# A change to a kernel

A Trainium2 kernel in Tile for eight cores. Each change is traced through the code before it is run; then its result is given, and at the end why.

## The inputs

From the reference program:

~~~python
kernel_name = 'mk_cond_seq_d1_seqx_r2_bbc130'
~~~

The reference program's inputs, by name, type and shape, before any split over the cores:

~~~text
x: bfloat16 [2, 2048, 512]
cond_1024: bfloat16 [2, 512]
L0_cond_Wq: bfloat16 [512, 512]
L0_cond_bq: bfloat16 [512]
L0_cond_Wk: bfloat16 [512, 512]
L0_cond_bk: bfloat16 [512]
L0_cond_Wv: bfloat16 [512, 512]
L0_cond_bv: bfloat16 [512]
L0_cond_Wo: bfloat16 [512, 512]
L0_cond_bo: bfloat16 [512]
L0_cond_W1: bfloat16 [512, 1024]
L0_cond_b1: bfloat16 [1024]
L0_cond_W2: bfloat16 [1024, 512]
L0_cond_b2: bfloat16 [512]
L0_cond_Wada: bfloat16 [512, 3072]
L0_cond_bada: bfloat16 [3072]
~~~

## The kernel

This version passes the check below.

~~~python
from concourse import mybir
import concourse.bass as bass
from concourse.masks import make_identity
BF = mybir.dt.bfloat16
F32 = mybir.dt.float32
AF = mybir.ActivationFunctionType
OP = mybir.AluOpType
PE = mybir.EngineType.PE
ACT = mybir.EngineType.Activation
GROUPS = [list(range(8))]
D, L, FF = 512, 2048, 1024
EPS = 1e-6
SCALE = 32 ** -0.5
SHIFT = 80.0
SUM_MIN, SUM_MAX = 1e-31, 1e33
def input_shard_spec():
    hp = ("core_b", "hbm")
    return {
        "x": ("core_a", None, None),
        "L0_cond_Wada": (None, ("core_a", "core_b", "hbm")),
        "L0_cond_bada": (("core_a", "core_b", "hbm"),),
        "L0_cond_Wq": (None, hp),
        "L0_cond_Wk": (None, hp),
        "L0_cond_Wv": (None, hp),
        "L0_cond_bq": (hp,),
        "L0_cond_bk": (hp,),
        "L0_cond_bv": (hp,),
    }
def kernel(tc, ins, outs):
    nc = tc.nc
    x, cond = ins["x"], ins["cond_1024"]
    W = {k: ins["L0_cond_" + k] for k in
         ("Wq", "bq", "Wk", "bk", "Wv", "bv", "Wo", "bo", "W1", "b1", "W2", "b2", "Wada", "bada")}
    out = outs[0]
    pid = nc.partition_id()
    with tc.sbuf_pool(name="const", bufs=1) as cp, tc.sbuf_pool(name="work", bufs=2) as wp, \
            tc.psum_pool(name="ps", bufs=1) as ps, tc.manual_schedule():
        nc.scalar.preload_act_table_set("natural_log_exp_and_others")
        ident = cp.tile([128, 128], BF, name="ident")
        make_identity(nc, ident[:])
        bsel = nc.vector.partition_id() // 4
        xg = [cp.tile([128, 2, 2, 512], BF, name=f"xg{g}") for g in range(4)]
        rowa = cp.tile([16, 128], BF, name="rowa")
        rowb = cp.tile([16, 128], BF, name="rowb")
        wada = cp.tile([128, 4, 384], BF, name="wada")
        wqkv = cp.tile([128, 3, 4, 128], BF, name="wqkv")
        wo = cp.tile([128, 4, 512], BF, name="wo")
        w1 = cp.tile([128, 4, 1024], BF, name="w1")
        w2 = cp.tile([128, 8, 512], BF, name="w2")
        bvb = cp.tile([128, 128], BF, name="bvb")
        brow = cp.tile([128, 2, 512], BF, name="brow")
        xown = cp.tile([128, 4, 512], BF, name="xown")
        xv = x[0].rearrange("(i b m a t) d -> a b i t m d", b=2, m=2, a=2, t=2)
        def ldx(g, t, eng):
            eng.dma_start(out=xg[g][:, t], in_=xv[g // 2, g % 2, :, t])
        def row(v):
            return v.rearrange("(k p) -> k p", p=128)
        nc.scalar.dma_start(out=rowa[0:8, :], in_=cond.rearrange("b (k p) -> (b k) p", p=128))
        nc.scalar.dma_start(out=rowa[8:11, :], in_=row(W["bada"][:]))
        nc.sync.dma_start(out=wada[:], in_=W["Wada"][:, :].rearrange("(k p) d -> p k d", p=128))
        ldx(0, 0, nc.sync)
        ldx(0, 1, nc.sync)
        def ldw(i):
            return nc.sync.dma_start(out=wqkv[:, i], in_=W[("Wq", "Wk", "Wv")[i]][:, :].rearrange("(k p) d -> p k d", p=128))
        ldw(1)
        ldw(0)
        nc.scalar.dma_start(out=rowb[0:1, :], in_=row(W["bq"][:]))
        nc.scalar.dma_start(out=rowb[1:2, :], in_=row(W["bk"][:]))
        nc.scalar.dma_start(out=rowb[2:10, :], in_=row(W["b1"][:]))
        def late_loads():
            first = ldw(2)
            nc.sync.dma_start(out=bvb[:], in_=W["bv"][:].rearrange("(o d) -> o d", o=1).broadcast_to([128, 128]))
            for g in (1, 2, 3):
                for t in range(2):
                    ldx(g, t, nc.sync)
            nc.sync.dma_start(out=wo[:], in_=W["Wo"][:, :].rearrange("(k p) d -> p k d", p=128))
            nc.sync.dma_start(out=w1[:], in_=W["W1"][:, :].rearrange("(k p) d -> p k d", p=128))
            nc.sync.dma_start(out=w2[:], in_=W["W2"][:, :].rearrange("(k p) d -> p k d", p=128))
            for i, src in enumerate((W["bo"][:], W["b2"][:])):
                nc.sync.dma_start(out=brow[:, i, :], in_=src.rearrange("(o d) -> o d", o=1).broadcast_to([128, 512]))
            nc.sync.dma_start(
                out=xown[:],
                in_=x[0].rearrange("(j h p) d -> p h j d", j=4, p=128)[:, :, bass.ds(pid % 4, 1), :].rearrange("p h j d -> p h (j d)"))
            return first
        zeros = cp.tile([128, 512], BF, name="zeros")
        nc.vector.memset(zeros[:], 0.0)
        ones = cp.tile([128, 128], BF, name="ones")
        nc.vector.memset(ones[:], 1.0)
        mhalf = cp.tile([128, 4], F32, name="mhalf")
        nc.gpsimd.memset(mhalf[:], -0.5)
        QT = cp.tile([128, 4, 512], BF, name="QT")
        KT = cp.tile([128, 2048], BF, name="KT")
        VO = cp.tile([128, 16, 4, 64], BF, name="VO")
        nc.gpsimd.memset(VO[:].rearrange("p t h e -> p (t h) e")[:, :, 32:64], 1.0)
        Q2 = [cp.tile([128, 2, 512], BF, name=f"Q2_{h}") for h in range(2)]
        K2 = [cp.tile([128, 2048], BF, name=f"K2_{h}") for h in range(2)]
        nc.vector.memset(Q2[0][:], 0.0)
        nc.vector.memset(K2[0][:], 0.0)
        tail = []
        def mtile(name, shape=(128, 512), dt=F32):
            tag = "m"
            if tail:
                tail[0] += 1
                tag = "mS"[tail[0] % 2]
            return ps.tile(list(shape), dt, name=name, tag=tag, bufs=2)
        ada = cp.tile([128, 24], F32, name="ada")
        cols = cp.tile([128, 10], F32, name="cols")
        sc = cp.tile([128, 4, 2], BF, name="sc")
        ca = cp.tile([128, 11], F32, name="ca")
        every = cp.tile([128, 8, 6], F32, name="every")
        def cond1(during):
            pt = mtile("pt", dt=BF)
            nc.tensor.transpose(pt[:, 0:11], rowa[0:11, :], ident[0:11, 0:11])
            nc.vector.tensor_copy(out=ca[:], in_=pt[:, 0:11])
            sg = cp.tile([128, 8], F32, name="sg")
            nc.scalar.activation(out=sg[:], in_=ca[:, 0:8], func=AF.Exp, scale=-1.0)
            during()
            nc.vector.tensor_scalar_add(sg[:], sg[:], 1.0)
            nc.vector.reciprocal(out=sg[:], in_=sg[:])
            nc.vector.tensor_tensor(out=sc[:].rearrange("p k b -> p b k"), in0=sg[:].rearrange("p (b k) -> p b k", b=2),
                                    in1=ca[:, 0:8].rearrange("p (b k) -> p b k", b=2), op=OP.mult)
        def cond2():
            p = mtile("pa", (128, 3, 2))
            for m in range(3):
                for k in range(4):
                    nc.tensor.matmul(p[:, m, :], lhsT=wada[:, k, 128 * m:128 * m + 128], rhs=sc[:, k, :], start=(k == 0), stop=(k == 3))
            mine = cp.tile([128, 2, 3], F32, name="mine")
            made = nc.vector.tensor_tensor(out=mine[:].rearrange("p b m -> p m b"), in0=p[:],
                                           in1=ca[:, 8:11].unsqueeze(2).broadcast_to([128, 3, 2]), op=OP.add)
            with tc.collective(replica_groups=GROUPS, shared_outs=[every[:]], sems=1) as cc:
                (recv,) = cc.sems
                inc = cc.remote_dma_broadcast_einops(every[:], mine[:].rearrange("p b m -> p (b m)"), remote_sem=recv, repeat="R p f -> S p R f")
                cc.wait_inc(recv, inc, acquire=[every[:]])
            clear1()
            first = late_loads()
            tc.add_manual_dep(first.ins, made.ins.name, mybir.DependencyInfo(mybir.DependencyClass.Sync, mybir.DependencyReason.DATA),
                              reason="the bulk loads stay behind the small exchange")
        def cond3():
            pt = mtile("pt2", dt=BF)
            nc.tensor.transpose(pt[:, 0:10], rowb[0:10, :], ident[0:10, 0:10])
            nc.vector.tensor_copy(out=cols[:], in_=pt[:, 0:10])
        def cond4():
            nc.vector.tensor_copy(out=ada[:].rearrange("p (r m) -> p r m", r=8), in_=every[:, :, bass.ds(bsel * 3, 3)])
        wqs = cp.tile([128, 3, 4, 128], BF, name="wqs")
        qkb = cp.tile([128, 2], F32, name="qkb")
        vb = cp.tile([128, 128], F32, name="vb")
        sh = cp.tile([128, 4], BF, name="sh")
        s1 = cp.tile([128, 4], F32, name="s1")
        def qkv_weights():
            nc.vector.tensor_scalar_add(s1[:], ada[:, 4:8], 1.0)
            nc.vector.tensor_copy(out=sh[:], in_=ada[:, 0:4])
            for k in range(4):
                nc.vector.tensor_scalar(out=wqs[:, 0:2, k, :], in0=wqkv[:, 0:2, k, :], scalar1=s1[:, k:k + 1], scalar2=None, op0=OP.mult)
            p = mtile("pb")
            for i in range(2):
                for k in range(4):
                    nc.tensor.matmul(p[:, i:i + 1], lhsT=wqkv[:, i, k, :], rhs=sh[:, k:k + 1], start=(k == 0), stop=(k == 3))
            nc.vector.tensor_tensor(out=qkb[:], in0=p[:, 0:2], in1=cols[:, 0:2], op=OP.add)
        def v_weights(p):
            for k in range(4):
                nc.vector.tensor_scalar(out=wqs[:, 2, k, :], in0=wqkv[:, 2, k, :], scalar1=s1[:, k:k + 1], scalar2=None, op0=OP.mult)
            shb = cp.tile([128, 4, 128], BF, name="shb")
            nc.vector.tensor_copy(out=shb[:], in_=sh[:].unsqueeze(2).broadcast_to([128, 4, 128]))
            for k in range(4):
                nc.tensor.matmul(p[:, 0:128], lhsT=shb[:, k, :], rhs=wqkv[:, 2, k, :], start=(k == 0), stop=(k == 3))
        def rstd_act(mv, rs):
            n = rs.shape[1]
            lv = wp.tile([128, 4], F32, name="lv")
            nc.scalar.activation(out=lv[:, 0:n], in_=mv[:, :, 1], func=AF.Ln, bias=EPS)
            nc.scalar.activation(out=rs, in_=lv[:, 0:n], func=AF.Exp, scale=-0.5)
        def rstd_pool(mv, rs, R=slice(0, 128)):
            n = rs.shape[1]
            ve = wp.tile([128, 4], F32, name="ve")
            nc.vector.tensor_scalar_add(ve[R, 0:n], mv[:, :, 1], EPS)
            nc.gpsimd.tensor_tensor(out=rs, in0=ve[R, 0:n], in1=mhalf[R, 0:n], op=OP.pow)
        def neg_mean(mv, rs, nm):
            nc.vector.scalar_tensor_tensor(out=nm, in0=mv[:, :, 0], scalar=-1.0, in1=rs, op0=OP.mult, op1=OP.mult)
        xns, hTs, stat = {}, {}, {}
        def ln1_bn(g, hf, t):
            xf = xg[g][:].rearrange("p a b d -> p (a b) d")
            if t == 0:
                stat[g, hf] = [wp.tile([128, 2, 6], F32, name="st"), wp.tile([128, 2, 2], F32, name="mv"), wp.tile([128, 2], F32, name="rs")]
            nc.vector.bn_stats(out=stat[g, hf][0][:, t, :], in_=xf[:, 2 * hf + t, :])
        def ln1_rs(g, hf):
            st, mv, rs = stat[g, hf]
            for t in range(2):
                nc.vector.bn_aggr(out=mv[:, t, :], in_=st[:, t, :])
            (rstd_act if g < 2 else rstd_pool)(mv, rs[:])
        def ln1_stats(g, hf):
            for t in range(2):
                ln1_bn(g, hf, t)
            ln1_rs(g, hf)
        def ln1_first(g):
            ln1_stats(g, 0)
            ln1_bn(g, 1, 0)
            if g > 1:
                ln1_bn(g, 1, 1)
                ln1_rs(g, 1)
            ln1_xn(g, 0)
            if g == 1:
                ln1_bn(g, 1, 1)
                ln1_rs(g, 1)
        def ln1_xn(g, hf):
            if g not in xns:
                xns[g] = wp.tile([128, 4, 512], BF, name="xn")
            xn = xns[g]
            xf = xg[g][:].rearrange("p a b d -> p (a b) d")
            _, mv, rs = stat.pop((g, hf))
            nm = wp.tile([128, 2], F32, name="nm")
            neg_mean(mv, rs[:], nm[:])
            for t in range(2):
                o, x_ = xn[:, 2 * hf + t, :], xf[:, 2 * hf + t, :]
                if True:
                    eng = nc.gpsimd if (g > 0 and t == 1 and (g, hf) != (1, 1)) else nc.vector
                    eng.tensor_scalar(out=o, in0=x_, scalar1=rs[:, t:t + 1], scalar2=nm[:, t:t + 1], op0=OP.mult, op1=OP.add)
        def tr1(g, t):
            if t == 0:
                hTs[g] = wp.tile([128, 4, 512], BF, name="hT", bufs=2)
            hT, xn = hTs[g], xns[g]
            p = ps.tile([128, 4, 128], BF, name="ptr0", tag="S", bufs=2) if g == 0 else mtile("ptr", (128, 4, 128), BF)
            for k in range(4):
                nc.tensor.transpose(p[:, k, :], xn[:, t, 128 * k:128 * k + 128], ident[:])
            if g < 3:
                nc.scalar.copy(out=hT[:, :, 128 * t:128 * t + 128], in_=p[:])
            else:
                nc.vector.tensor_copy(out=hT[:, :, 128 * t:128 * t + 128], in_=p[:])
        def bank():
            bank.n += 1
            return ps.tile([128, 512], F32, name=f"acc{bank.n % 2}")
        bank.n = 0
        def big(name):
            return ps.tile([128, 2, 512], F32, name=name, tag="S", bufs=2)
        def kq_mm(g, i):
            p = bank()
            for k in range(4):
                nc.tensor.matmul(p[:], lhsT=wqs[:, i, k, :], rhs=hTs[g][:, k, :], start=(k == 0), stop=(k == 3))
            return p
        def bias_add(eng, out, p, col):
            if eng is nc.scalar:
                eng.activation(out=out, in_=p, func=AF.Identity, bias=col)
            else:
                eng.tensor_scalar(out=out, in0=p, scalar1=col, scalar2=None, op0=OP.add)
        def proj_k(g, eng):
            p = kq_mm(g, 1)
            kc = slice(512 * g, 512 * g + 512)
            bias_add(eng, KT[:, kc], p[:], qkb[:, 1:2])
            for j in range(2):
                nc.gpsimd.tensor_copy(out=K2[0][64 * j:64 * j + 32, kc], in_=KT[0:32, kc])
        def proj_q(g, eng, direct=False):
            a, b = g // 2, g % 2
            qc = slice(256 * b, 256 * b + 256)
            p = kq_mm(g, 0)[:].rearrange("p (t c) -> p t c", t=2)
            if direct:
                for j in range(2):
                    bias_add(eng, Q2[0][64 * j:64 * j + 32, a, qc], p[0:32, j, :], qkb[0:32, 0:1])
            bias_add(eng, QT[:, 2 * a:2 * a + 2, qc], p, qkb[:, 0:1])
            if not direct:
                for j in range(2):
                    nc.gpsimd.tensor_copy(out=Q2[0][64 * j:64 * j + 32, a, qc], in_=QT[0:32, 2 * a + j, qc])
        def proj_v(g, p):
            pv = p.rearrange("p (t e) -> p t e", t=4)
            for t in range(4):
                for k in range(4):
                    nc.tensor.matmul(pv[:, t, :], lhsT=hTs[g][:, k, 128 * t:128 * t + 128], rhs=wqs[:, 2, k, :], start=(k == 0), stop=(k == 3))
        def add_v(g, p):
            nc.vector.tensor_tensor(out=VO[:, 4 * g:4 * g + 4, :, 0:32], in0=p.rearrange("p (t h e) -> p t h e", t=4, h=4),
                                    in1=vb[:].rearrange("p (h e) -> p h e", h=4).unsqueeze(1).broadcast_to([128, 4, 4, 32]), op=OP.add)
        def clear1():
            nc.gpsimd.memset(Q2[1][:], 0.0)
            nc.gpsimd.memset(K2[1][:], 0.0)
        def replicate(h):
            for j in range(2):
                for a in range(2):
                    nc.sync.dma_start(out=Q2[h % 2][64 * j:64 * j + 32, a, :], in_=QT[32 * h:32 * h + 32, 2 * a + j, :])
                nc.sync.dma_start(out=K2[h % 2][64 * j:64 * j + 32, :], in_=KT[32 * h:32 * h + 32, :])
        b1c = cp.tile([128, 8], F32, name="b1c")
        b2r = cp.tile([128, 512], F32, name="b2r")
        xres = cp.tile([128, 4, 512], F32, name="xres")
        gm = cp.tile([128, 2, 512], BF, name="gm")
        def late():
            s2 = cp.tile([128, 4], F32, name="s2")
            sh2 = cp.tile([128, 4], BF, name="sh2")
            nc.vector.tensor_scalar_add(s2[:], ada[:, 16:20], 1.0)
            nc.vector.tensor_copy(out=sh2[:], in_=ada[:, 12:16])
            dgs = []
            for n, c0 in enumerate((8, 20)):
                dg = wp.tile([128, 4, 128], BF, name="dg", bufs=2)
                for m in range(4):
                    nc.vector.tensor_scalar(out=dg[:, m, :], in0=ident[:], scalar1=ada[:, c0 + m:c0 + m + 1], scalar2=None, op0=OP.mult)
                dgs.append(dg)
            yield "d", 2
            yield "lock"
            for n, dg in enumerate(dgs):
                p = mtile("pg")
                nc.tensor.matmul(p[:], lhsT=ones[:], rhs=dg[:].rearrange("p a b -> p (a b)"), start=True, stop=True)
                nc.vector.tensor_copy(out=gm[:, n, :], in_=p[:])
                yield 512
            for k in range(4):
                nc.vector.tensor_tensor(out=wo[:, k, :], in0=wo[:, k, :], in1=gm[:, 0, :], op=OP.mult)
            bor = cp.tile([128, 512], F32, name="bor")
            nc.gpsimd.tensor_tensor(out=bor[:], in0=brow[:, 0, :], in1=gm[:, 0, :], op=OP.mult)
            for c in range(4):
                nc.gpsimd.tensor_tensor(out=xres[:, c, :], in0=xown[:, c, :], in1=bor[:], op=OP.add)
            nc.gpsimd.tensor_tensor(out=b2r[:], in0=brow[:, 1, :], in1=gm[:, 1, :], op=OP.mult)
            for k in range(8):
                nc.gpsimd.tensor_tensor(out=w2[:, k, :], in0=w2[:, k, :], in1=gm[:, 1, :], op=OP.mult)
            p = mtile("pb1")
            for m in range(8):
                for k in range(4):
                    nc.tensor.matmul(p[:, m:m + 1], lhsT=w1[:, k, 128 * m:128 * m + 128], rhs=sh2[:, k:k + 1], start=(k == 0), stop=(k == 3))
                if m % 2:
                    yield 512
            nc.vector.tensor_tensor(out=b1c[:], in0=p[:, 0:8], in1=cols[:, 2:10], op=OP.add)
            for k in range(4):
                nc.vector.tensor_scalar(out=w1[:, k, :], in0=w1[:, k, :], scalar1=s2[:, k:k + 1], scalar2=None, op0=OP.mult)
            yield "unlock", 2
        def q_cols(h, part, j, c0, c1):
            q = Q2[h % 2][64 * j:64 * j + 64]
            if h < 3:
                return q[:, part, c0:c1]
            return q.rearrange("p a (m i) -> p a m i", m=4)[:, :, :, 64 * part:64 * part + 64]
        def s_unit(h, part, segs):
            s = ps.tile([128, 2, 512], F32, name="S", bufs=2)
            for kt, c0, c1, off in segs:
                for j in range(2):
                    for c in range(2):
                        o = s[64 * c:64 * c + 64, j, off:off + c1 - c0]
                        if h == 3:
                            o = o.rearrange("p (a m i) -> p a m i", a=2, m=4)
                        nc.tensor.matmul(o, lhsT=K2[h % 2][64 * j:64 * j + 64, 128 * kt + 64 * c:128 * kt + 64 * c + 64],
                                         rhs=q_cols(h, part, j, c0, c1), start=True, stop=True, skip_group_check=True)
            p = wp.tile([128, 2, 512], BF, name="P", bufs=8)
            nc.scalar.activation(out=p[:], in_=s[:], func=AF.Exp, scale=SCALE, bias=-SHIFT)
            return p
        acc = {}
        def av_unit(h, part, segs, p):
            if (h, part) not in acc:
                acc[h, part] = [bank(), bank()]
            o = acc[h, part]
            for kt, c0, c1, off in segs:
                for r in range(2):
                    for j in range(2):
                        nc.tensor.matmul(o[r][64 * j:64 * j + 64, c0:c1], lhsT=VO[64 * r:64 * r + 64, kt, h, :],
                                         rhs=p[64 * r:64 * r + 64, j, off:off + c1 - c0],
                                         start=(kt == 0), stop=False, skip_group_check=True)
        heads = {}
        lo = cp.tile([128, 16], F32, name="lo")
        hi = cp.tile([128, 16], F32, name="hi")
        nc.gpsimd.memset(lo[:], 1.0)
        nc.gpsimd.memset(hi[:], 1.0)
        pick = cp.tile([128, 128], BF, name="pick")
        nc.gpsimd.memset(pick[:], 0.0)
        for j in range(2):
            nc.gpsimd.memset(pick[64 * j + 32:64 * j + 64, :], 1.0)
        def bad_rows(o, R):
            bad = cp.tile([128, 2, 16], BF, name="bad")
            nc.vector.tensor_scalar(out=bad[:, 0, :], in0=lo[:], scalar1=SUM_MIN, scalar2=None, op0=OP.is_lt)
            nc.vector.tensor_scalar(out=bad[:, 1, :], in0=hi[:], scalar1=SUM_MAX, scalar2=None, op0=OP.is_gt)
            p = mtile("pbad")
            nc.tensor.matmul(p[:, 0:32], lhsT=pick[:], rhs=bad[:].rearrange("p a b -> p (a b)"), start=True, stop=True)
            nc.vector.tensor_reduce(out=o, in_=p[R, 0:32], op=OP.max, axis=mybir.AxisListType.X)
        def normalize(h, part):
            o = acc.pop((h, part))
            if h not in heads:
                heads[h] = wp.tile([128, 4, 128], BF, name="A")
            A = heads[h]
            t0 = wp.tile([128, 512], F32, name="t0", bufs=1)
            t1 = wp.tile([128, 512], F32, name="t1", bufs=1)
            if (h, part) == (3, 1):
                nc.scalar.copy(out=t0[:], in_=o[0][:])
            else:
                nc.vector.tensor_copy(out=t0[:], in_=o[0][:])
            nc.vector.tensor_tensor(out=t1[:], in0=o[1][:], in1=t0[:], op=OP.add)
            zt = wp.tile([128, 16, 32], F32, name="zt", bufs=1)
            nc.vector.transpose(zt[:].rearrange("p a b -> p (a b)"), t1[:])
            rc = wp.tile([128, 16], F32, name="rc", bufs=1)
            nc.vector.tensor_scalar(out=rc[:], in0=zt[:, :, 0], scalar1=SUM_MIN, scalar2=SUM_MAX, op0=OP.max, op1=OP.min)
            nc.vector.reciprocal(out=rc[:], in_=rc[:])
            rz = wp.tile([128, 512], F32, name="rz", bufs=1)
            nc.vector.transpose(rz[:].rearrange("p (a b) -> p a b", b=32), rc[:].unsqueeze(2).broadcast_to([128, 16, 32]))
            for j in range(2):
                ov, zv = t1[64 * j:64 * j + 32, :], rz[64 * j + 32:64 * j + 64, :]
                if h < 3:
                    q = 64 * part + 32 * j
                    nc.vector.tensor_tensor(out=A[q:q + 32].rearrange("p a b -> p (a b)"), in0=ov, in1=zv, op=OP.mult)
                else:
                    for a in range(2):
                        q = 64 * a + 32 * j
                        nc.vector.tensor_tensor(out=A[q:q + 32, :, 64 * part:64 * part + 64],
                                                in0=ov.rearrange("p (a m i) -> p a m i", a=2, m=4)[:, a],
                                                in1=zv.rearrange("p (a m i) -> p a m i", a=2, m=4)[:, a], op=OP.mult)
            nc.vector.tensor_tensor(out=lo[:], in0=lo[:], in1=zt[:, :, 0], op=OP.min)
            nc.vector.tensor_tensor(out=hi[:], in0=hi[:], in1=zt[:, :, 0], op=OP.max)
        us, xbs, ges = {}, {}, {}
        class Prod:
            def __init__(self, name):
                self.p = [mtile(f"{name}{r}") for r in range(1 if tail else 2)]
            def mm(self, rows, cols, lhsT, rhs, start, stop):
                if len(self.p) == 1:
                    nc.tensor.matmul(self.p[0][rows, cols], lhsT=lhsT, rhs=rhs, start=start, stop=stop)
                    return
                for r in range(2):
                    for c in range(rows.start, rows.stop, 64):
                        nc.tensor.matmul(self.p[r][c:c + 64, cols], lhsT=lhsT[64 * r:64 * r + 64, c - rows.start:c - rows.start + 64],
                                         rhs=rhs[64 * r:64 * r + 64], start=start, stop=stop, skip_group_check=True)
            def add(self, out, view, other):
                if len(self.p) == 2:
                    t = wp.tile([128, 512], F32, name="two")
                    nc.vector.tensor_tensor(out=view(t), in0=view(self.p[0]), in1=other, op=OP.add)
                    other = view(t)
                nc.vector.tensor_tensor(out=out, in0=view(self.p[-1]), in1=other, op=OP.add)
        def norm2(x1, R):
            st = wp.tile([128, 2, 6], F32, name="st")
            mv = wp.tile([128, 2, 2], F32, name="mv")
            rs = wp.tile([128, 2], F32, name="rs")
            nm = wp.tile([128, 2], F32, name="nm")
            nc.vector.bn_stats(out=st[R, 0, :], in_=x1[R, :])
            nc.vector.bn_aggr(out=mv[R, 0, :], in_=st[R, 0, :])
            rstd_pool(mv[R, 0:1, :], rs[R, 0:1], R)
            neg_mean(mv[R, 0:1, :], rs[R, 0:1], nm[R, 0:1])
            xn = wp.tile([128, 512], BF, name="xn2")
            nc.vector.tensor_scalar(out=xn[R, :], in0=x1[R, :], scalar1=rs[R, 0:1], scalar2=nm[R, 0:1], op0=OP.mult, op1=OP.add)
            xb = wp.tile([128, 512], F32, name="xb", bufs=4)
            nc.gpsimd.tensor_tensor(out=xb[R, :], in0=x1[R, :], in1=b2r[R, :], op=OP.add)
            return xn, xb
        def turn2(xn, R):
            n = R.stop - R.start
            q = mtile("ptr2", (128, 4, 128), BF)
            for k in range(4):
                nc.tensor.transpose(q[:, k, 0:n], xn[R, 128 * k:128 * k + 128], ident[R, R])
            h2 = wp.tile([128, 4, 128], BF, name="h2")
            nc.vector.tensor_copy(out=h2[:, :, 0:n], in_=q[:, :, 0:n])
            return h2
        def post_a(blk):
            h, r0, n = blk
            R = slice(r0, r0 + n)
            A = heads[h]
            yield "lock"
            p = Prod("po")
            for k in range(4):
                p.mm(R, slice(0, 512), A[:, k, R], wo[:, k, :], k == 0, k == 3)
                yield 4 * n
            x1 = wp.tile([128, 512], F32, name="x1", bufs=2)
            p.add(x1[R, :], lambda t: t[R, :], xres[R, h, :])
            yield "unlock", 2
            xn, xbs[blk] = norm2(x1, R)
            yield "d", 5
            yield "lock"
            yield "mark"
            h2 = turn2(xn, R)
            yield 512
            yield "d", 1
            yield "mark"
            u = us[blk] = wp.tile([128, 8, 128], F32, name="u", bufs=3)
            for hf in range(2):
                p = Prod("pu")
                for m in range(4):
                    for k in range(4):
                        f = 512 * hf + 128 * m
                        p.mm(slice(0, 128), slice(128 * m, 128 * m + n), w1[:, k, f:f + 128], h2[:, k, 0:n], k == 0, k == 3)
                        if k == 1:
                            yield 400
                    if m < 3:
                        yield 400
                def view(t):
                    return t[:, :].rearrange("p (m n) -> p m n", m=4)[:, :, 0:n]
                p.add(u[:, 4 * hf:4 * hf + 4, 0:n], view, b1c[:, 4 * hf:4 * hf + 4].unsqueeze(2).broadcast_to([128, 4, n]))
                if tail and r0 + n > 64 and h == 3:
                    gelu_half(blk, hf)
                elif hf == 0:
                    yield "d", 1
            yield "unlock", 2
        def gelu_half(blk, hf):
            n = blk[2]
            if blk not in ges:
                ges[blk] = wp.tile([128, 8, 128], BF, name="ge", bufs=3)
            nc.scalar.activation(out=ges[blk][:, 4 * hf:4 * hf + 4, 0:n], in_=us[blk][:, 4 * hf:4 * hf + 4, 0:n], func=AF.Gelu)
        def gelu(*blks):
            for blk in blks:
                for hf in range(2):
                    gelu_half(blk, hf)
            yield "d", 3
        ov = out.rearrange("b (j h p) d -> h p (b j) d", j=4, p=128)
        anybad = cp.tile([128, 1], mybir.dt.int32, name="anybad")
        def gather(R, y, w):
            G = wp.tile([128, 8, w], BF, name=f"G{w}", tag="G", bufs=2)
            with tc.collective(replica_groups=GROUPS, shared_outs=[G[R]], sems=1) as cc:
                (recv,) = cc.sems
                inc = cc.remote_dma_broadcast_einops(G[R], y, remote_sem=recv, repeat="R p f -> S p R f")
                cc.wait_inc(recv, inc, acquire=[G[R]])
            return G
        def exact():
            tail.clear()
            every_row = slice(0, 128)
            Ax = xg[0][:].rearrange("p a b (c d) -> p (a b c) d", d=128)
            for h in range(4):
                O = xg[2][:, h // 2, h % 2, :]
                H = slice(32 * h, 32 * h + 32)
                QTf = QT[:].rearrange("p a b -> p (a b)")
                with tc.For_i(0, 16, 1) as t:
                    qx = wp.tile([128, 128], BF, name="qx", bufs=1)
                    nc.vector.tensor_copy(out=qx[H, :], in_=QTf[H, bass.ds((t % 4) * 512 + (t // 4) * 128, 128)])
                    sx = [ps.tile([128, 2, 512], F32, name="S", bufs=2) for _ in range(2)]
                    top = wp.tile([128, 2], F32, name="top", bufs=1)
                    for c in range(4):
                        nc.tensor.matmul(sx[c // 2][:, c % 2, :], lhsT=qx[H, :], rhs=KT[H, 512 * c:512 * c + 512], start=True, stop=True)
                    for c in range(2):
                        nc.vector.tensor_reduce(out=top[:, c:c + 1], in_=sx[c][:], op=OP.max, axis=mybir.AxisListType.XY)
                    nb = wp.tile([128, 1], F32, name="nb", bufs=1)
                    nc.vector.tensor_tensor(out=nb[:], in0=top[:, 0:1], in1=top[:, 1:2], op=OP.max)
                    nc.vector.tensor_scalar(out=nb[:], in0=nb[:], scalar1=-SCALE, scalar2=None, op0=OP.mult)
                    acx = bank()
                    for c in range(2):
                        px = wp.tile([128, 2, 512], BF, name="P", bufs=8)
                        nc.scalar.activation(out=px[:], in_=sx[c][:], func=AF.Exp, scale=SCALE, bias=nb[:])
                        for b in range(2):
                            tp = mtile("tp", (128, 4, 128), BF)
                            for k in range(4):
                                nc.tensor.transpose(tp[:, k, :], px[:, b, 128 * k:128 * k + 128], ident[:])
                            pt = wp.tile([128, 4, 128], BF, name="ptx", bufs=2)
                            nc.vector.tensor_copy(out=pt[:], in_=tp[:])
                            for k in range(4):
                                kt = 8 * c + 4 * b + k
                                nc.tensor.matmul(acx[:, 0:64], lhsT=pt[:, k, :], rhs=VO[:, kt, h, :], start=(kt == 0), stop=(kt == 15))
                    rx = wp.tile([128, 1], F32, name="rx", bufs=1)
                    nc.vector.reciprocal(out=rx[:], in_=acx[:, 32:33])
                    nc.vector.tensor_scalar(out=O[:, bass.ds(t * 32, 32)], in0=acx[:, 0:32], scalar1=rx[:], scalar2=None, op0=OP.mult)
                tp = mtile("tp", (128, 4, 128), BF)
                for k in range(4):
                    nc.tensor.transpose(tp[:, k, :], O[:, 128 * k:128 * k + 128], ident[:])
                nc.vector.tensor_copy(out=Ax[:, 4 * h:4 * h + 4, :], in_=tp[:])
            yx = xg[1][:].rearrange("p a b d -> p (a b d)")
            with tc.For_i(0, 4, 1) as h:
                p = mtile("po")
                for k in range(4):
                    nc.tensor.matmul(p[:], lhsT=Ax[:, bass.ds(h * 4 + k, 1), :].rearrange("p a b -> p (a b)"), rhs=wo[:, k, :], start=(k == 0), stop=(k == 3))
                x1 = wp.tile([128, 512], F32, name="x1", bufs=2)
                nc.vector.tensor_tensor(out=x1[:], in0=p[:], in1=xres[:, bass.ds(h, 1), :].rearrange("p a b -> p (a b)"), op=OP.add)
                xn, xb = norm2(x1, every_row)
                h2 = turn2(xn, every_row)
                g = wp.tile([128, 8, 128], BF, name="ge", bufs=3)
                u = wp.tile([128, 8, 128], F32, name="u", bufs=3)
                for hf in range(2):
                    p = mtile("pu", (128, 4, 128))
                    for m in range(4):
                        for k in range(4):
                            f = 512 * hf + 128 * m
                            nc.tensor.matmul(p[:, m, :], lhsT=w1[:, k, f:f + 128], rhs=h2[:, k, :], start=(k == 0), stop=(k == 3))
                    nc.vector.tensor_tensor(out=u[:, 4 * hf:4 * hf + 4, :], in0=p[:],
                                            in1=b1c[:, 4 * hf:4 * hf + 4].unsqueeze(2).broadcast_to([128, 4, 128]), op=OP.add)
                    nc.scalar.activation(out=g[:, 4 * hf:4 * hf + 4, :], in_=u[:, 4 * hf:4 * hf + 4, :], func=AF.Gelu)
                p = mtile("py")
                for k in range(8):
                    nc.tensor.matmul(p[:], lhsT=g[:, k, :], rhs=w2[:, k, :], start=(k == 0), stop=(k == 7))
                nc.vector.tensor_tensor(out=yx[:, bass.ds(h * 512, 512)], in0=p[:], in1=xb[:], op=OP.add)
            for h in range(4):
                G = gather(every_row, yx[:, 512 * h:512 * h + 512], 512)
                nc.sync.dma_start(out=ov[h], in_=G[:])
        def post_b(blk):
            h, r0, n = blk
            R = slice(r0, r0 + n)
            ge, xb = ges[blk], xbs[blk]
            yield "lock"
            p = Prod("py")
            for k in range(8):
                p.mm(R, slice(0, 512), ge[:, k, 0:n], w2[:, k, :], k == 0, k == 7)
                if k < 7:
                    yield 4 * n
            yield "mark"
            last = blk == blocks[4]
            w = 514 if last else 512
            y = wp.tile([128, 514], BF, name="y")
            if last:
                nc.vector.memset(y[R, 512:514], 0.0)
                bad_rows(y[R, 512:513], R)
            p.add(y[R, 0:512], lambda t: t[R, :], xb[R, :])
            yield "unlock", 2
            G = gather(R, y[R, 0:w], w)
            nc.sync.dma_start(out=ov[h, R], in_=G[R, :, 0:512])
            if last:
                f = cp.tile([128, 1], F32, name="f")
                nc.vector.tensor_reduce(out=f[R, :], in_=G[R, :, 512], op=OP.max, axis=mybir.AxisListType.X)
                nc.vector.tensor_copy(out=anybad[R, :], in_=f[R, :])
            yield 0
        def warm(n):
            p = mtile("wm")
            for _ in range(n):
                nc.tensor.matmul(p[:], lhsT=zeros[:, 0:128], rhs=zeros[:], start=True, stop=True)
        def drain(gen):
            for _ in gen:
                pass
        def chain(*gens):
            for g in gens:
                yield from g
        units = [(h, part, [(kt, 0, 512, 0)]) for h in range(4) for part in range(2) for kt in range(16)]
        warm(4)
        cond1(lambda: ln1_bn(0, 0, 0))
        warm(3)
        ln1_bn(0, 0, 1)
        cond2()
        ln1_rs(0, 0)
        ln1_stats(0, 1)
        ln1_xn(0, 0)
        ln1_xn(0, 1)
        warm(4)
        cond3()
        warm(2)
        for t in range(4):
            tr1(0, t)
            warm(1)
        cond4()
        qkv_weights()
        warm(1)
        proj_k(0, nc.scalar)
        proj_q(0, nc.scalar)
        b0 = big("b0")
        v_weights(b0[:, 1, :])
        proj_v(0, b0[:, 0, :])
        ln1_first(1)
        nc.vector.tensor_tensor(out=vb[:], in0=b0[:, 1, 0:128], in1=bvb[:], op=OP.add)
        ln1_xn(1, 1)
        add_v(0, b0[:, 0, :])
        b1 = big("b1")
        for t in range(4):
            tr1(1, t)
            if t < 3:
                for _ in range(2):
                    nc.tensor.matmul(b1[:, 1, :], lhsT=zeros[:, 0:128], rhs=zeros[:], start=True, stop=True)
        ln1_first(2)
        ln1_xn(2, 1)
        ln1_first(3)
        proj_q(1, nc.scalar, True)
        proj_k(1, nc.scalar)
        def vall(g):
            p = bank()
            proj_v(g, p[:])
            add_v(g, p[:])
        def group(g, eng):
            for t in range(4):
                yield lambda t=t: tr1(g, t)
            yield lambda: proj_k(g, eng)
            yield lambda: vall(g)
            yield lambda: proj_q(g, eng)
        pend = []
        steps = iter([*group(2, nc.scalar), *group(3, nc.vector)])
        EARLY = (0, 0, 2, 2, 2, 2, 2, 2)
        for i, n in enumerate(EARLY):
            for _ in range(n):
                next(steps)()
            pend.append((*units[i], s_unit(*units[i])))
            if i == 0:
                ln1_xn(3, 1)
                vall(1)
        for st in steps:
            st()
        replicate(1)
        LAG = 3
        left = {(h, a): 16 for h in range(4) for a in range(2)}
        blocks = [(0, 0, 128), (1, 0, 128), (2, 0, 128), (3, 0, 64), (3, 64, 64)]
        def retire(i):
            u = pend.pop(0)
            av_unit(*u)
            ha = u[0:2]
            left[ha] -= 1
            if left[ha] == 0:
                normalize(*ha)
                return ha
        fill = [[0, late(), False]]
        credit = 0
        lock = [None, 0]
        def step(i):
            for st in fill[:3]:
                if st[0] > i or (st[2] and (lock[0] or lock[1] > i)):
                    continue
                if st[2]:
                    lock[0], st[2] = st, False
                r = next(st[1], None)
                if r is None:
                    fill.remove(st)
                elif r == "lock":
                    if lock[0] is not st:
                        st[2] = True
                elif r == "mark":
                    pass
                elif isinstance(r, tuple):
                    if r[0] == "unlock":
                        lock[:] = [None, i + r[1]]
                    else:
                        st[0] = i + r[1]
                else:
                    return r
                return 0
        def run(*gens):
            for g in gens:
                for _ in g:
                    pass
        last_a = post_a(blocks[3])
        def until(gen, mark=True):
            for r in gen:
                if mark and r == "mark":
                    return
        def after(i, ha):
            h, part = ha
            if part == 1 and h < 3:
                if h < 2:
                    replicate(h + 2)
                fill.append([i + 5, post_a(blocks[h]), False])
                if h == 1:
                    fill[-1][1] = chain(fill[-1][1], iter([("d", 3)]), gelu(blocks[0], blocks[1]), post_b(blocks[0]))
                if h == 2:
                    fill.append([i + 6, post_b(blocks[1]), False])
            if ha == (3, 0):
                fill.insert(0, [i + 5, last_a, False])
        for i, u in enumerate(units[len(EARLY):], len(EARLY)):
            pend.append((*u, s_unit(*u)))
            for _ in range(2):
                if len(pend) > (LAG if pend[0][0:2] in acc else LAG + 2):
                    ha = retire(i)
                    if ha is not None:
                        after(i, ha)
            credit = min(credit + (1500 if i < 24 else 500), 1600 if i < 24 else 510)
            while credit > 0:
                r = step(i)
                if r is None:
                    break
                credit -= r
        k = len(units)
        others = [st for st in fill if st[1] is not last_a]
        while pend:
            if len(pend) > 1:
                for _ in range(2):
                    for st in others:
                        next(st[1], None)
            retire(len(units))
        tail.append(0)
        for st in others:
            run(st[1])
        run(gelu(blocks[2]))
        for st in fill:
            if st[1] is last_a:
                run(last_a)
        run(gelu(blocks[3]))
        b2_, b3_, b4_ = (post_b(blocks[n]) for n in (2, 3, 4))
        a4 = post_a(blocks[4])
        run(b2_)
        until(a4)
        until(b3_)
        until(a4)
        run(b3_)
        run(a4, b4_)
        with tc.If(nc.values_load(anybad[64:65, 0:1]) > 0):
            exact()
~~~

## The check

Each version is built for the chip and then run in the instruction-level simulator with its race detector on. The run must end, and the outputs must be finite and agree with the reference within bounds. A version can fail by a data race, a semaphore race, a deadlock, NaN or inf, wrong values, a read of memory that it has not written, or a refusal by the build. The simulator fills memory that was never written with NaN and refuses most reads of bytes that still belong to an earlier tile. Tile gives a tile its slot at its first write; tiles of one tag take their slots in the order in which the code first writes them, while other ready work may be reordered; a deadlock over slots is found when the kernel is built. The race detector takes semaphore waits and drains, with what follows from them, as order. Queue order serves between TensorE's matmuls and transposes, except in the row-tile case below; on another engine it does not order a compute instruction's write after an earlier compute instruction's read, whatever the distance. It also counts as data races, when nothing orders them, two engines on one PSUM bank and 32-partition quadrant, reads included; two matmuls from different row tiles of one tiling mode into one bank and quadrant; and two Pool instructions in which different Q7 cores both read or both write the same 16 partitions, the cores being counted from each operand's start partition. A wait on an engine's compute instruction covers its earlier compute instructions. Most reads of SBUF or PSUM bytes last written under another tensor's name are refused, padding included.

## Change 1, to the kernel above

~~~diff
--- before.py
+++ after.py
@@ -319,7 +319,7 @@
             if h < 3:
                 return q[:, part, c0:c1]
             return q.rearrange("p a (m i) -> p a m i", m=4)[:, :, :, 64 * part:64 * part + 64]
-        def s_unit(h, part, segs):
+        def s_unit(h, part, segs, n=4):
             s = ps.tile([128, 2, 512], F32, name="S", bufs=2)
             for kt, c0, c1, off in segs:
                 for j in range(2):
@@ -329,8 +329,8 @@
                             o = o.rearrange("p (a m i) -> p a m i", a=2, m=4)
                         nc.tensor.matmul(o, lhsT=K2[h % 2][64 * j:64 * j + 64, 128 * kt + 64 * c:128 * kt + 64 * c + 64],
                                          rhs=q_cols(h, part, j, c0, c1), start=True, stop=True, skip_group_check=True)
-            p = wp.tile([128, 2, 512], BF, name="P", bufs=8)
-            nc.scalar.activation(out=p[:], in_=s[:], func=AF.Exp, scale=SCALE, bias=-SHIFT)
+            p = xg[n // 2][:, n % 2] if n < 4 else wp.tile([128, 2, 512], BF, name="P", bufs=8)[:]
+            nc.scalar.activation(out=p, in_=s[:], func=AF.Exp, scale=SCALE, bias=-SHIFT)
             return p
         acc = {}
         def av_unit(h, part, segs, p):
@@ -643,11 +643,11 @@
             yield lambda: proj_q(g, eng)
         pend = []
         steps = iter([*group(2, nc.scalar), *group(3, nc.vector)])
-        EARLY = (0, 0, 2, 2, 2, 2, 2, 2)
+        EARLY = (0, 0, 4, 0, 2, 1, 4, 0, 1, 1, 1, 0)
         for i, n in enumerate(EARLY):
             for _ in range(n):
                 next(steps)()
-            pend.append((*units[i], s_unit(*units[i])))
+            pend.append((*units[i], s_unit(*units[i], i)))
             if i == 0:
                 ln1_xn(3, 1)
                 vall(1)
@@ -713,7 +713,7 @@
                 fill.insert(0, [i + 5, last_a, False])
         for i, u in enumerate(units[len(EARLY):], len(EARLY)):
             pend.append((*u, s_unit(*u)))
-            for _ in range(2):
+            for _ in range(3 if i < 20 else 2):
                 if len(pend) > (LAG if pend[0][0:2] in acc else LAG + 2):
                     ha = retire(i)
                     if ha is not None:
~~~

### Trace

1. Hunks in order.
 - `s_unit` gains `n=4`.
 - Its output becomes `xg[n // 2][:, n % 2]` for n < 4, otherwise a full view of a tag "P" tile (8 slots). It touches xg[0], xg[1] and ACT's output operand.
 - `EARLY` grows from 8 to 12 entries. It touches the order of group steps, tags m, hT, acc0/acc1, S and P.
 - The early call passes `i` as n.
 - Retirement becomes up to three per trip for i < 20. It touches PE order, acc banks and P releases.

2. Shapes. xg[g] is [128, 2, 2, 512] BF, so `xg[n // 2][:, n % 2]` is [128, 2, 512]. That matches `s[:]` and P's shape. `av_unit` slices `p[64 * r:64 * r + 64, j, off:...]`, legal on either view. n = 0..3 gives xg[0] halves 0 and 1, then xg[1] halves 0 and 1: four disjoint places. Later calls use n = 4 or more, or the default, so xg[2] and xg[3] are never chosen. `kq_mm(g, 0)[:].rearrange` shows a view outliving its tile name, so `[:]` loses nothing.

3. Does anyone still need x in xg[0] or xg[1]? Readers are `bn_stats` in `ln1_bn` and the `tensor_scalar` in `ln1_xn`. For g = 0 and g = 1 the last is `ln1_xn(1, 1)`, written before `b1 = big("b1")`, ahead of `s_unit` 0. The remaining i == 0 call is `ln1_xn(3, 1)`, on xg[3]. The loads are earlier in the code too. Exp's write after DVE and Pool reads is across engines; Tile derives the wait from the same-tile access history. None of those readers waits on an Exp of a unit. No cycle, no race.

4. Later use of xg. `exact()` writes `Ax` over xg[0] and `yx` over xg[1], after all `av_unit` reads in code. Ax is filled for h = 0..3, 4 blocks each, so all 16 blocks before reading; yx is filled in 4 x 512. No stale P is read as another value.

5. EARLY by hand. Each group yields 4 + 3 = 7 steps, 14 in all. The new sum is 4+2+1+4+1+1+1 = 14, so `next(steps)` never runs out and `for st in steps` is empty.
 - i=2: tr1(2, 0..3). i=4: proj_k(2), vall(2). i=5: proj_q(2).
 - i=6: tr1(3, 0..3). i=8: proj_k(3). i=9: vall(3). i=10: proj_q(3).
Units 0..11 are h=0, part 0, kt=i. kt 8..11 needs K2[0] columns 1024..1535, from proj_k(2) at i=4. kt 12 at i=12 needs proj_k(3), done at i=8. Part 0 queries come from g = 0 and 1, done before the loop. Every read has its writer earlier.

6. Slots in that loop. hT for g=3 reuses g=1's slot; its last reader is vall(1) at i=0. Four tr1 tiles rotate two m slots, each emptied by an ACT or DVE copy behind only earlier Exps. The bank sequence is vall(1), proj_k, vall, proj_q for g=2, then g=3: the same parity as before, all evacuated before `av_unit` 0 takes two banks. Pool's copies keep their order among themselves.

7. Does tag P overflow? Units 4..11 fill all 8 slots. Exp 12 needs unit 4's slot, yet trip 12 retires only 0, 1, 2 (pend 13 to 10). Trip 13 issues S13, then AV 3, 4, 5. Is S13 blocked by Exp 12, ahead of AV 4 on PE? S has two slots: S13 takes S11's, released by Exp 11, which precedes Exp 12. So S13 runs, AV 3 and 4 run, and Exp 12 proceeds. S14 needs Exp 12, now free. Exp 13 needs AV 5, in trip 13; Exps 14, 15, 16 need AV 6, 7, 8, in trip 14. AV 0..5 depend on Exps 0..5, VO and the acc banks, none behind Exp 12. In trip 12 `late()` issues only DVE work and then `yield "d", 2`, so no ACT work sits in between. The old code also wrote its ninth P ahead of the freeing AV. No deadlock.

8. Retire counts. Pend after trips: 12→10, 13→8, 14→6, 15→4, 16→3, 17→3. Trip 18 retires unit 15 and normalizes (0,0); the next check, 3 > 5, stops. Only one `ha` per trip. From there the state equals the old schedule's. `late()` starts at 12 with about 3072 credit units to spend, done long before `post_a` is appended near trip 34.

9. PE row tiles: AV keeps row half r in bank o[r], and S keeps row half j in bank j. Adding a third AV pair per trip changes neither mapping.

10. Weighing: the riskiest new access is Exp 12's slot, closed by S13 needing only Exp 11 and by AV 4 in trip 13. The xg reuse is closed by `ln1_xn(1, 1)` preceding unit 0. No fault is found; the forecast is a pass.

Verdict before the run: it passes the check (chance of passing: 86 in 100).

### Result

The version passed the check.

## Why change 1 passed

A near version deadlocked:

~~~text
concourse.bass_interp.DeadlockException: Deadlock detected!
Tile P_735 (needed by I-736, InstActivation from kernel.py::333) is waiting for a slot of tag 'P' (without tag= or offset=, a tile's tag is its name) of pool 'work' (bufs=8); all of that tag's slots are held by P_606, P_621, P_653, P_660, P_675, P_700, P_715, P_722.
Tile S_776 (needed by I-777, InstMatmult from kernel.py::330) is waiting for a slot of tag 'S' (without tag= or offset=, a tile's tag is its name) of pool 'ps' (bufs=2); all of that tag's slots are held by S_730, S_761.
If the tiles on a line above must be live at the same time, raise bufs= for their tag or give some of them another tag.
[cut]
~~~

From that version to this one:

~~~diff
--- before.py
+++ after.py
@@ -714,5 +714,5 @@
         for i, u in enumerate(units[len(EARLY):], len(EARLY)):
             pend.append((*u, s_unit(*u)))
-            for _ in range(2):
+            for _ in range(3 if i < 20 else 2):
                 if len(pend) > (LAG if pend[0][0:2] in acc else LAG + 2):
                     ha = retire(i)
~~~

It could most easily have broken at tag "P". `EARLY` has 12 entries; units 0 to 3 write into xg[0] and xg[1], so units 4 to 11 fill all 8 slots. The Exp of unit 12 needs unit 4's slot, which only `av_unit` of unit 4 frees. The scores of unit 14 need the S slot of unit 12, which that same Exp releases. So `av_unit` 4 must stand before the scores of unit 14 on TensorE.

`for _ in range(3 if i < 20 else 2)` ensures it: trip 12 retires units 0, 1, 2 and trip 13 retires 3, 4, 5, before trip 14 writes its S tile.

With `range(2)`, trips 12 and 13 retire only units 0 to 3, none of which holds a P slot. `av_unit` 4 then stands behind the scores of unit 14. The message fits. By slot order P_735 is unit 12's tile, the eight holders are units 4 to 11, and S_776 is unit 14's, with S_730 and S_761 those of units 12 and 13. The cycle is P_735 on `av_unit` 4, that on S_776, and S_776 on P_735.

The rule is the stated Tile one, a tile takes its slot at first write, and a tag's tiles are first written in code order, together with `tc.manual_schedule()`, under which each engine issues its instructions in code order, so `av_unit` 4 cannot pass the scores of unit 14 on TensorE. The build found the near version's cycle, so nothing of that version reached a chip.

The trace in hindsight. The forecast was right. Step 7 decided it: S13 needs only Exp 11, and trip 13 issues "AV 3, 4, 5", so AV 4 precedes the scores of unit 14. The recount agrees: trips 12 to 18 leave 10, 8, 6, 4, 3, 3, 3 in `pend`, and `EARLY` sums to 14 against 14 group steps. The pass settles, for the simulator, the doubts over the xg reuse in step 3 and the slots in step 7; no chip run is shown. No step rested on left-out lines.

To carry over. When more units are issued ahead of their consumers, and some of their outputs lie outside the pool, count how many retirements pass before one frees a pool slot. Check that the freeing matmul stands on TensorE before the first matmul that needs the blocked activation.
